# Graph message passing with layer norm and top-2 mixture of experts

A Trainium2 kernel in raw Bass, and a series of changes to it. Each change is traced through the code, then its result is given.

The kernel normalizes the node rows and multiplies them by the graph weight into `h_rows`, while a counting sort on the tensor, vector and GpSimd engines places edge records by source tile in `edges_sorted`. It then gathers `h_rows` by edge and sums the results into `acc` through PSUM, with `pick` matrices built on the vector engine. A router takes the two best experts per node in turns of `LANES` tiles, and GpSimd scatters each row, packed as fp16 high and low halves plus four note words, into per-expert regions of `expert_in`. An expert loop reads blocks of 256 rows, runs both weight layers, gates the result and adds it to `out` with accumulating indirect DMAs. Large buffers such as `recs`, `work`, `rows` and `acc` are reused from phase to phase, and explicit semaphore counts order all engines and DMAs.

## The inputs

The reference program's inputs, by name, type and shape:

~~~text
x: float32 [12500, 256]
src: int32 [200000]
dst: int32 [200000]
edge_weight: float32 [200000]
L0_gnn_weight: float32 [256, 256]
L0_gnn_b: float32 [256]
L0_ffn_gamma: float32 [256]
L0_ffn_beta: float32 [256]
L0_ffn_Wr: float32 [256, 8]
L0_ffn_br: float32 [8]
L0_ffn_W1: float32 [8, 256, 512]
L0_ffn_b1: float32 [8, 512]
L0_ffn_W2: float32 [8, 512, 256]
L0_ffn_b2: float32 [8, 256]
~~~

## The kernel

This version passes the check below. Parts that the changes do not touch are left out, as marked.

~~~python
from contextlib import ExitStack
import concourse.bass as bass
from concourse import mybir
F32 = mybir.dt.float32
I32 = mybir.dt.int32
U32 = mybir.dt.uint32
BF16 = mybir.dt.bfloat16
F16 = mybir.dt.float16
ALU = mybir.AluOpType
ACT = mybir.ActivationFunctionType
AX_X = mybir.AxisListType.X
P = 128
NODES, D = 12500, 256
EDGES = 200000
EXPERTS, HID = 8, 512
EPS = 1e-5
NT = -(-NODES // P)
TAIL = NODES - (NT - 1) * P
KD, KH = D // P, HID // P
PER = 16
COLS = NT * PER
assert COLS * P >= EDGES
LAST = EDGES - (P - 1) * COLS
assert 0 < LAST <= COLS
BINS = NT + 1
GRP = 4
GRPS = PER // GRP
CHAINS = 2 * GRP
STEPS = -(-((EDGES + NT * (P - 1)) // P) // (2 * PER)) * 2
SLOTT = STEPS * PER
NSLOT = SLOTT * P
FAR = 1 << 20
BEYOND = float(1 << 25)
EROWS = 2 * P
NE = (2 * NODES + EXPERTS * (EROWS - 1)) // EROWS
NE += NE % 2
FILLS = 16
ECAP = (-(-NODES // EROWS) + 1) * EROWS
ZERO_AT = EXPERTS * ECAP
LANES = 7
TURNS = NT // LANES
assert TURNS * LANES == NT and TURNS % 2 == 0
HL = 2 * D
NOTE = 4
ROW = HL // 2 + NOTE
WSCALE = 64.0
HUGE = 3.0e38
def done(steps, name, i):
    return i * len(steps) + steps.index(name) + 1
def rounds(eng, n, body):
    body(0)
    with eng.Fori(1, n - 1) as i:
        body(i)
    body(n - 1)
def is_first(i):
    return isinstance(i, int) and i == 0
def is_last(i, n):
    return isinstance(i, int) and i == n - 1
LN_DVE = ("stats", "aggr", "rstd", "norm")
LN_ACT = ("std", "nT", "h")
LN_PE = ("nT", "h")
POS = ("int", "row", "col", "addr", "rec")
RT_DVE = ("stats", "aggr", "rstd", "scaled", "xn")
RT_ACT = ("std", "high")
TOP = ("logits", "max1", "equal1", "number1", "first1", "hot1", "masked",
       "max2", "equal2", "number2", "first2", "hot2", "chosen")
PLACE = ("slot", "taken", "own", "sum", "int")
GATES = ("node", "next", "first", "total", "gate1", "gate2")
EX_PE = ("up_a", "up_b", "down")
EX_ACT = ("gelu_a", "gelu_b")
EX_DVE = ("high_a", "low_a", "high_b", "low_b", "y", "gated")
def gnn_moe(nc, x, src, dst, edge_weight, gw, gb, gamma, beta, wr, br, w1, b1, w2, b2, out):
    h_rows = nc.dram_tensor("h_rows", (NT * P, D), F32).ap()
    edges_sorted = nc.dram_tensor("edges_sorted", (NSLOT, 4), I32).ap()
    expert_in = nc.dram_tensor("expert_in", (ZERO_AT + EROWS, ROW), I32).ap()
    with ExitStack() as ctx:
        def sb(name, shape, dt=F32):
            return ctx.enter_context(nc.sbuf_tensor(name, shape, dt))
        def sem(name):
            return ctx.enter_context(nc.semaphore(name))
        def sem2(name):
            return [sem(f"{name}{i}") for i in range(2)]
        acc = sb("acc", [P, NT, D])
        flat = acc[:, :, :].rearrange("p t d -> p (t d)")
        wsize = EXPERTS * KD * HID // 2
        w1h, w1l = (flat[:, k * wsize:(k + 1) * wsize].bitcast(F16)
                    .rearrange("p (e k n) -> p e k n", e=EXPERTS, k=KD) for k in range(2))
        w2h, w2l = (flat[:, k * wsize:(k + 1) * wsize].bitcast(F16)
                    .rearrange("p (e k n) -> p e k n", e=EXPERTS, k=KH) for k in range(2, 4))
        b2_sb = flat[:, 4 * wsize:4 * wsize + EXPERTS * D].rearrange("p (e n) -> p e n", e=EXPERTS)
        assert 4 * wsize + EXPERTS * D <= NT * D
        recs = sb("recs", [P, COLS, 4], I32)
        recs_f = recs[:, :, :].bitcast(F32)
        bins16 = sb("bins16", [P, COLS], BF16)
        src_sb, dst_sb = (flat[:, k * COLS:(k + 1) * COLS].bitcast(I32) for k in range(2))
        ew_sb = flat[:, 2 * COLS:3 * COLS]
        ramp_i = flat[:, 3 * COLS:3 * COLS + SLOTT].bitcast(I32)
        late = recs_f.rearrange("p t w -> p (t w)")
        y_rt = late[:, 0:2 * LANES * D].rearrange("p (b s n) -> p b s n", b=2, s=LANES)
        xnT_rt = late[:, 2 * LANES * D:3 * LANES * D].rearrange("p (s n) -> p s n", s=LANES)
        stats_at = 3 * LANES * D
        mv_x1 = late[:, stats_at:stats_at + 2 * NT].rearrange("p (t w) -> p t w", w=2)
        std_x1, rstd_x1, shift_x1 = (late[:, stats_at + k * NT:stats_at + (k + 1) * NT] for k in range(2, 5))
        ended = late[0:1, stats_at:stats_at + NE * EXPERTS].rearrange("p (j e) -> p j e", e=EXPERTS)
        ex_xT = late[:, 0:4 * EROWS].bitcast(F16).rearrange("p (s n) -> p s n", s=2)
        ex_hh, ex_hl = (late[:, 4 * EROWS * (1 + k):4 * EROWS * (2 + k)].bitcast(F16)
                        .rearrange("p (s n) -> p s n", s=2) for k in range(2))
        ex_row = late[:, 12 * EROWS:12 * EROWS + 4 * ROW].rearrange("p (s h n) -> p s h n", s=2, h=2)
        ex_words, ex_x = (late[:, 12 * EROWS:12 * EROWS + 4 * ROW].bitcast(dt)
                          .rearrange("p (s h n) -> p s h n", s=2, h=2) for dt in (I32, F16))
        assert 12 * EROWS + 4 * ROW <= stats_at
        fill = sb("fill", [P, SLOTT // FILLS, 4], I32)
        fill_f = fill[:, :, :].bitcast(F32)
        ramp = sb("ramp", [P, SLOTT])
        past = sb("past", [P, SLOTT], BF16)
        empty = sb("empty", [P, EROWS // P, ROW], I32)
        tri = sb("tri", [P, P], BF16)
        rest = sb("rest", [P, P], BF16)
        ones = sb("ones", [P, P], BF16)
        onesf = sb("onesf", [P, P])
        ident = sb("ident", [P, P])
        ident16 = sb("ident16", [P, P], F16)
        valid = sb("valid", [P, 1])
        eps = sb("eps", [P, 1])
        gw_sb = sb("gw_sb", [P, KD, D])
        gb_sb = sb("gb_sb", [P, D])
        gamma_sb = sb("gamma_sb", [P, D])
        beta_sb = sb("beta_sb", [P, D])
        wr_sb = sb("wr_sb", [P, KD, EXPERTS])
        br_sb = sb("br_sb", [P, EXPERTS])
        work = sb("work", [P, 4 * KD * HID])
        one_hots = BINS * PER // 2
        hot = work[:, 0:2 * one_hots].bitcast(BF16).rearrange("p (s b c) -> p s b c", s=2, b=BINS)
        numbers = work[:, 2 * one_hots:3 * one_hots].bitcast(BF16).rearrange("p (b c) -> p b c", b=BINS)
        prod = work[:, 3 * one_hots:3 * one_hots + 2 * BINS * GRP].rearrange("p (s b c) -> p s b c", s=2, b=BINS)
        w_in = work[:, :].rearrange("p (b w n) -> p b w n", b=2, w=2)
        rows = sb("rows", [P, PER, D])
        rows_flat = rows[:, :, :].rearrange("p k d -> p (k d)")
        pairs = rows_flat[:, 0:2 * LANES * ROW].bitcast(F16).rearrange("p (b s n) -> p b s n", b=2, s=LANES)
        notes = rows_flat[:, 0:2 * LANES * ROW].rearrange("p (b s n) -> p b s n", b=2, s=LANES)[:, :, :, D:ROW]
        row_words = rows_flat[:, 0:2 * LANES * ROW].bitcast(I32).rearrange("p (b s n) -> p b s n", b=2, s=LANES)
        ex_h = rows_flat[:, 0:8 * EROWS].rearrange("p (s n) -> p s n", s=2)
        ex_y = rows_flat[:, 8 * EROWS:12 * EROWS].rearrange("p (s h n) -> p s h n", s=2, h=2)
        totals, base = (rows_flat[:, k * CHAINS * BINS:(k + 1) * CHAINS * BINS]
                        .rearrange("p (c b) -> p c b", c=CHAINS) for k in range(2))
        binsum = sb("binsum", [P, BINS])
        bintile_i = sb("bintile_i", [P, BINS], I32)
        bintile = sb("bintile", [P, BINS])
        binend = sb("binend", [P, BINS])
        endcol = sb("endcol", [P, 1])
        tile_bin = sb("tile_bin", [1, SLOTT], I32)
        pos = sb("pos", [P, 2, PER])
        pos_i = sb("pos_i", [P, 2, PER], I32)
        pos_row = sb("pos_row", [P, 2, PER], I32)
        pos_col = sb("pos_col", [P, 2, PER], I32)
        addr = sb("addr", [P, 2, PER], I32)
        rec_out = sb("rec_out", [P, 2, PER, 4], I32)
        xin = sb("xin", [P, 2, D])
        stats = sb("stats", [P, 2, 6])
# ... lines 160 to 164 left out
        h_out = sb("h_out", [P, 2, D])
        rec_in = sb("rec_in", [P, 2, PER, 4], I32)
        rec_in_f = rec_in[:, :, :, :].bitcast(F32)
        pick = sb("pick", [P, 4, P])
# ... lines 169 to 179 left out
        first = sb("first", [P, 2, LANES])
        node = sb("node", [P, LANES])
        chosen = sb("chosen", [P, LANES + 1, EXPERTS], BF16)
        slot = sb("slot", [P, LANES, EXPERTS])
        own = sb("own", [P, 2, LANES, EXPERTS])
        own_slot = sb("own_slot", [P, 2, LANES])
        taken = sb("taken", [P, EXPERTS])
        taken_i = sb("taken_i", [1, EXPERTS], I32)
        slot_st = sb("slot_st", [P, 2, 2, LANES], I32)
        note = sb("note", [P, 2, 2, NOTE])
        is_top = sb("is_top", [P, 2, 2])
        gate_top = sb("gate_top", [P, 2, 2])
# ... lines 192 to 205 left out
        bank = [ctx.enter_context(nc.psum_tensor(f"bank{i}", [P, 512], F32)) for i in range(8)]
        NG = GRP * BINS
        assert NG <= 512
        def counts(b):
            return bank[b][:, 0:NG].rearrange("p (b c) -> p b c", c=GRP)
        def hot_of(sub, gidx):
            return hot[:, sub, :, GRP * gidx:GRP * gidx + GRP]
# ... lines 213 to 244 left out
        def held(eng, which, s, value):
            eng.wait_ge(s, value)
            eng.sem_inc(s_held[which], 1)
        def loads(eng, ap, top):
            return nc.values_load_multi_w_load_instructions(
                ap, engines=(eng.engine,), min_val=0, max_val=top, skip_runtime_bounds_check_because="a table of the program's own")[1]
        x_rows = x
        NP_ = NT // 2
# ... lines 253 to 256 left out
        def _(sp):
            def spread(ap, dst_sb, s):
                full = (P - 1) * COLS
                sp.dma_start(dst_sb[0:P - 1, :], ap[0:full].rearrange("(p t) -> p t", t=COLS)).then_inc(s, 16)
                sp.dma_start(dst_sb[P - 1:P, 0:LAST], ap[full:EDGES].rearrange("(p t) -> p t", p=1)).then_inc(s, 16)
# ... lines 262 to 268 left out
            for ap, t in ((gb, gb_sb), (gamma, gamma_sb), (beta, beta_sb), (br, br_sb)):
                sp.dma_start(t[:, :], ap.partition_broadcast(P)).then_inc(s_par, 16)
            sp.wait_ge(s_zero, 2)
            part = SLOTT // FILLS
            grid = edges_sorted.rearrange("(p t) w -> p t w", p=P)
            for k in range(FILLS):
                sp.dma_start(grid[:, k * part:(k + 1) * part, :], fill[:, :, :]).then_inc(s_fill, 16)
            sp.dma_start(expert_in[ZERO_AT:ZERO_AT + EROWS, :].rearrange("(p t) d -> p (t d)", p=P),
                         empty[:, :, :].rearrange("p t d -> p (t d)")).then_inc(s_zeroed, 16)
            def node_tile(i):
                for sub in range(2):
# ... lines 280 to 291 left out
            def sorted_step(i):
                for sub in range(2):
                    step = 2 * i + sub
                    if not is_first(i):
                        sp.wait_ge(s_sum, PER * (step - 1))
                    sp.dma_start(rec_in[:, sub, :, :],
                                 grid[:, bass.ds(step * PER, PER), :]).then_inc(s_recin[sub], 16)
# ... lines 299 to 301 left out
            for k in range(LANES):
                n = min(TURNS, NT - 1 - k * TURNS)
                sp.dma_start(out_grid[:, k * TURNS:k * TURNS + n, :],
                             acc[:, k * TURNS:k * TURNS + n, :]).then_inc(s_x1st, 16)
            sp.dma_start(out[(NT - 1) * P:NODES, :], acc[0:TAIL, NT - 1, :]).then_inc(s_x1st, 16)
            sp.wait_ge(s_tail, 1)
            tails = loads(sp, taken_i[0:1, :], ZERO_AT - EROWS)
            for e in range(EXPERTS):
                sp.dma_start(expert_in[bass.ds(tails[e], EROWS), :].rearrange("(p t) d -> p (t d)", p=P),
                             empty[:, :, :].rearrange("p t d -> p (t d)")).then_inc(s_zeroed, 16)
            for b in range(2):
                sp.wait_ge(s_disp[b], 32 * LANES * (TURNS // 2))
# ... lines 314 to 316 left out
            def load_rows(i, sub):
                block_at = loads(sp, tile_block[0:1, bass.ds(2 * i + sub, 1)], ZERO_AT // EROWS)[0]
                sp.dma_start(ex_words[:, sub], in_grid[:, bass.ds(block_at, 1), :, :]
                             .rearrange("p a h d -> p (a h) d")).then_inc(s_exin[sub], 16)
            for sub in range(2):
                load_rows(0, sub)
            def expert_step(i):
                if not is_last(i, NE // 2):
                    for sub in range(2):
                        sp.wait_ge(s_exT_pe[sub], i + 1)
                        sp.wait_ge(s_note[sub], i + 1)
                        load_rows(i + 1, sub)
            rounds(sp, NE // 2, expert_step)
        @block.gpsimd
        def _(pool):
            g = nc.gpsimd
            g.iota(ramp_i, [[1, SLOTT]], base=0, channel_multiplier=0).then_inc(s_const, 1)
            g.iota(numbers[:, :, :], [[1, BINS], [0, PER]], base=0, channel_multiplier=0,
                   allow_small_or_imprecise_dtypes=True).then_inc(s_numbers, 1)
            g.memset(tri[:, :], 1.0).then_inc(s_const, 1)
            g.memset(rest[:, :], 1.0).then_inc(s_const, 1)
# ... lines 338 to 346 left out
            g.affine_select(out=valid[:, :], in_=valid[:, :], compare_op=ALU.is_ge, fill=0.0, base=TAIL - 1,
                            pattern=[[0, 1]], channel_multiplier=-1).then_inc(s_const, 1)
            g.iota(node[:, :], [[P, LANES]], base=0, channel_multiplier=1,
                   allow_small_or_imprecise_dtypes=True).then_inc(s_numbers, 1)
            pool.wait_ge(s_fill, 16 * FILLS)
            def scatter_step(i):
                for sub in range(2):
                    held(pool, "pool", s_pos, done(POS, "rec", 2 * i + sub))
                    for k in range(PER):
                        pool.indirect_dma_start(
                            out=edges_sorted[:, :],
                            out_offset=bass.IndirectOffsetOnAxis(ap=addr[:, sub, k:k + 1], axis=0),
                            in_=rec_out[:, sub, k, :], in_offset=None,
                            bounds_check=NSLOT - 1, oob_is_err=False).then_inc(s_scat[sub], 16)
            rounds(pool, NP_, scatter_step)
# ... lines 362 to 364 left out
            def gather_step(i):
                for sub in range(2):
                    step = 2 * i + sub
                    held(pool, "pool", s_recin[sub], 16 * (i + 1))
                    for k in range(PER):
                        if k % 4 == 0 and not (is_first(i) and sub == 0):
                            held(pool, "pool", s_sum, PER * step - PER + k + 4)
                        pool.indirect_dma_start(
                            out=rows[:, k, :], out_offset=None, in_=h_rows[:, :],
                            in_offset=bass.IndirectOffsetOnAxis(ap=rec_in[:, sub, k, 0:1], axis=0),
                            bounds_check=NODES - 1, oob_is_err=False).then_inc(s_row[k], 16)
            rounds(pool, STEPS // 2, gather_step)
            def dispatch_turns(i):
                for b in range(2):
                    turn = 2 * i + b
                    held(pool, "pool", s_low, turn + 1)
                    held(pool, "pool", s_gates, done(GATES, "gate2", turn))
                    for k in range(LANES):
                        n = TAIL if is_last(i, TURNS // 2) and b and k == LANES - 1 else P
                        for c in range(2):
                            pool.indirect_dma_start(
                                out=expert_in[:, :],
                                out_offset=bass.IndirectOffsetOnAxis(ap=slot_st[0:n, b, c, k:k + 1], axis=0),
                                in_=row_words[0:n, b, k, :], in_offset=None,
                                bounds_check=ZERO_AT - 1, oob_is_err=False).then_inc(s_disp[b], 16)
            rounds(pool, TURNS // 2, dispatch_turns)
            pool.wait_ge(s_x1st, 16 * (LANES + 1))
            def add_step(i):
                for sub in range(2):
                    held(pool, "pool", s_ex_dve[sub], done(EX_DVE, "gated", i))
                    if sub:
                        held(pool, "pool", s_exst[0], 32 * (i + 1))
                    elif not is_first(i):
                        held(pool, "pool", s_exst[1], 32 * i)
                    for h in range(2):
                        pool.indirect_dma_start(
                            out=out[:, :], out_offset=bass.IndirectOffsetOnAxis(ap=node_st[:, sub, h:h + 1], axis=0),
                            in_=ex_y[:, sub, h, :], in_offset=None, compute_op=ALU.add,
                            bounds_check=NODES - 1, oob_is_err=False).then_inc(s_exst[sub], 16)
            rounds(pool, NE // 2, add_step)
            for sub in range(2):
# ... lines 406 to 411 left out
            def hist_step(i):
                for sub in range(2):
                    pe.wait_ge(s_hot, 2 * i + sub + 1)
                    for gidx in range(GRPS):
                        last = mm(counts(gidx % 2), ones[:, :], hot_of(sub, gidx),
                                  start=is_first(i) and sub == 0 and gidx < 2,
                                  stop=is_last(i, NP_) and sub == 1 and gidx >= GRPS - 2, skip_group_check=True)
                    last.then_inc(s_hist, 1)
# ... lines 420 to 432 left out
            def rank(t, sub, gidx):
                if gidx == 0:
                    pe.wait_ge(s_hot, t + (NT + 1))
                mm(counts(gidx % 2), tri[:, :], hot_of(sub, gidx), start=False, stop=False,
                   skip_group_check=True).then_inc(s_rank, 1)
            def count(t, sub, gidx):
                pe.wait_ge(s_read, GRPS * t + gidx + 1)
                mm(counts(gidx % 2), rest[:, :], hot_of(sub, gidx), start=False, stop=False,
                   skip_group_check=True).then_inc(s_count, 1)
            def ln_T(i, sub):
                pe.wait_ge(s_ln_dve[sub], done(LN_DVE, "norm", i))
                for k in range(KD):
                    last = nc.tensor.transpose(bank[2 + sub][:, k * P:(k + 1) * P],
                                               normed[:, sub, k * P:(k + 1) * P], ident[:, :])
                last.then_inc(s_ln_pe[sub], 1)
            def ln_h(i, sub):
                pe.wait_ge(s_ln_act[sub], done(LN_ACT, "nT", i))
                for k in range(KD):
                    last = mm(bank[4 + sub][:, 0:D], normedT[:, sub, k * P:(k + 1) * P], gw_sb[:, k, :],
                              start=(k == 0), stop=(k == KD - 1))
                last.then_inc(s_ln_pe[sub], 1)
# ... lines 454 to 517 left out
            def pairs_mm(dst_ap, left, right, first, last_one):
                for n, (a, b) in enumerate(((0, 0), (0, 1), (1, 0))):
                    ins = mm(dst_ap, left[a], right[b], start=first and n == 0, stop=last_one and n == 2,
                             skip_group_check=True)
                return ins
# ... lines 523 to 560 left out
        def _(act):
            a = nc.scalar
            act.wait_ge(s_made, 7)
            def std_of(sub, s, wait_sem, value):
                act.wait_ge(wait_sem, value)
                a.activation(std[:, sub, :], mv[:, sub, 1:2], ACT.Sqrt, bias=eps[:, 0:1]).then_inc(s, 1)
# ... lines 567 to 569 left out
                def take_T(sub):
                    act.wait_ge(s_ln_pe[sub], done(LN_PE, "nT", i))
                    a.copy(normedT[:, sub, :], bank[2 + sub][:, 0:D]).then_inc(s_ln_act[sub], 1)
                def take_h(sub):
                    if not is_first(i):
                        act.wait_ge(s_hst[sub], 16 * i)
                    act.wait_ge(s_ln_pe[sub], done(LN_PE, "h", i))
                    a.copy(h_out[:, sub, :], bank[4 + sub][:, 0:D]).then_inc(s_ln_act[sub], 1)
# ... lines 578 to 584 left out
            def load_weights(e):
                act.dma_start(w_in[:, e % 2, 0, :].rearrange("p (k n) -> p k n", k=KD),
                              w1[e].rearrange("(k p) n -> p k n", p=P)).then_inc(s_win[e % 2], 16)
                act.dma_start(w_in[:, e % 2, 1, :].rearrange("p (k n) -> p k n", k=KH),
                              w2[e].rearrange("(k p) n -> p k n", p=P)).then_inc(s_win[e % 2], 16)
            def high_weights(e):
                act.wait_ge(s_win[e % 2], 32 * (e // 2 + 1))
                for n, t in enumerate((w1h, w2h)):
                    a.activation(t[:, e].rearrange("p k n -> p (k n)"), w_in[:, e % 2, n, :], ACT.Copy,
                                 scale=WSCALE).then_inc(s_whigh, 1)
            def next_weights(e):
                high_weights(e)
                if e + 2 < EXPERTS:
                    act.wait_ge(s_wlow, 2 * e + 2)
                    load_weights(e + 2)
# ... lines 600 to 605 left out
            def y_of(turn, b):
                for k in range(LANES):
                    at = LANES * turn + k
                    a.activation(y_rt[:, b, k, :], acc[:, bass.ds(at, 1), :].rearrange("p a d -> p (a d)"),
                                 ACT.Identity, bias=shift_x1[:, bass.ds(at, 1)],
                                 scale=rstd_x1[:, bass.ds(at, 1)]).then_inc(s_y, 1)
            def ratio_of(turn):
                act.wait_ge(s_less, turn + 1)
                a.activation(ratio[:, :], less[:, :], ACT.Exp).then_inc(s_ratio, 1)
            y_of(0, 0)
            def router_turns(i):
                for b in range(2):
# ... lines 618 to 628 left out
                    act.wait_ge(s_rt_dve, done(RT_DVE, "xn", turn))
                    a.copy(pairs[:, b, :, 0:D], y_rt[:, b]).then_inc(s_rt_act, 1)
                    for k in range(0, LANES, 2):
                        n = min(2, LANES - k)
# ... lines 633 to 649 left out
            def take_xT(i):
                for sub in range(2):
                    act.wait_ge(s_exT_pe[sub], i + 1)
                    a.copy(ex_xT[:, sub, :], bank[4 * sub][:, :].bitcast(F16)).then_inc(s_exT_act[sub], 1)
            take_xT(0)
            def expert_step(i):
                exp = loads(act, tile_expert[0:1, bass.ds(2 * i, 2)], EXPERTS - 1)
                for sub in range(2):
                    for half in range(2):
                        held(act, "act", s_ex_pe[sub], done(EX_PE, ("up_a", "up_b")[half], i))
                        for c in range(2 * half, 2 * half + 2):
                            last = a.activation(ex_h[:, sub, c * EROWS:(c + 1) * EROWS],
                                                bank[4 * sub + 1 + half][:, c % 2 * EROWS:(c % 2 + 1) * EROWS],
                                                ACT.Gelu, bias=b1T[:, bass.ds(exp[sub] * KH + c, 1)],
                                                scale=1.0 / WSCALE)
# ... lines 665 to 669 left out
        def _(dve):
            v = nc.vector
            link_count = [0]
            def link(ins, s=s_mid):
                link_count[0] += 1
                ins.then_inc(s, 1)
                dve.wait_ge(s, link_count[0])
            v.memset(src_sb[:, :], NT * P).then_inc(s_made, 1)
            v.memset(dst_sb[:, :], 0).then_inc(s_made, 1)
            v.memset(ew_sb[:, :], 0.0).then_inc(s_made, 1)
            v.memset(ones[:, :], 1.0).then_inc(s_made, 1)
            v.memset(onesf[:, :], 1.0).then_inc(s_made, 1)
            v.memset(eps[:, :], EPS).then_inc(s_made, 1)
            v.memset(xin[:, :, :], 0.0).then_inc(s_made, 1)
            v.memset(chosen[:, :, :], 0.0)
            link(v.memset(fill[:, :, :], 0))
            v.memset(fill_f[:, :, 1], 2.0 * P)
            v.memset(fill[:, :, 0], FAR).then_inc(s_zero, 1)
            link(v.memset(empty[:, :, :], 0))
            v.memset(empty[:, :, :].bitcast(F32)[:, :, D:D + 1], float(FAR)).then_inc(s_zero, 1)
            dve.wait_ge(s_const, 1)
            link(v.tensor_copy(ramp[:, :], ramp_i))
            dve.wait_ge(s_src, 32)
            link(v.tensor_scalar(ramp_i[:, 0:COLS], src_sb[:, :], 7, None, ALU.arith_shift_right))
            v.tensor_copy(bins16[:, :], ramp_i[:, 0:COLS]).then_inc(s_recs, 1)
            link(v.tensor_scalar(src_sb[:, :], src_sb[:, :], P - 1, None, ALU.bitwise_and))
            v.tensor_copy(recs_f[:, :, 1], src_sb[:, :]).then_inc(s_recs, 1)
            dve.wait_ge(s_edge, 64)
            v.tensor_copy(recs[:, :, 0], dst_sb[:, :]).then_inc(s_recs, 1)
            v.tensor_copy(recs_f[:, :, 2], ew_sb[:, :]).then_inc(s_recs, 1)
            v.memset(recs[:, :, 3], 0).then_inc(s_recs, 1)
            dve.wait_ge(s_recs, 5)
            link(v.tensor_scalar(em8[:, :], ramp[:, 0:EXPERTS], float(EXPERTS), None, ALU.subtract))
            dve.wait_ge(s_const, 9)
            link(v.tensor_copy(ident16[:, :], ident[:, :]))
            v.sem_inc(s_cleared, 1)
            dve.wait_ge(s_par, 16 * 6)
            dve.wait_ge(s_numbers, 2)
            def one_hot(t, sub):
                cols = bins16[:, bass.ds(PER * t, PER)].unsqueeze(1).broadcast_to([P, BINS, PER])
                v.tensor_tensor(hot[:, sub, :, :], numbers[:, :, :], cols, ALU.is_equal).then_inc(s_hot, 1)
            def hist_step(i):
                for sub in range(2):
                    if not is_first(i):
                        dve.wait_ge(s_hist, 2 * i + sub - 1)
                    one_hot(2 * i + sub, sub)
            rounds(dve, NP_, hist_step)
            dve.wait_ge(s_hist, NT)
            for b in range(2):
                link(v.tensor_copy(totals[:, GRP * b:GRP * b + GRP, :], counts(b).rearrange("p b c -> p c b")))
            link(v.tensor_reduce(binsum[:, :], totals[:, :, :].rearrange("p c b -> p b c"), AX_X, ALU.add))
            link(v.tensor_scalar(binsum[:, :], binsum[:, :], float(P - 1), None, ALU.add))
            link(v.tensor_copy(bintile_i[:, :], binsum[:, :]))
            link(v.tensor_scalar(bintile_i[:, :], bintile_i[:, :], 7, None, ALU.arith_shift_right))
            link(v.tensor_copy(bintile[:, :], bintile_i[:, :]))
            link(v.tensor_tensor_scan(binend[:, :], onesf[:, 0:BINS], bintile[:, :], 0.0, ALU.mult, ALU.add))
            v.sem_inc(s_ends, 1)
            link(v.tensor_tensor(binsum[:, :], binend[:, :], bintile[:, :], ALU.subtract))
            link(v.tensor_scalar(base[:, 0, :], binsum[:, :], float(P), None, ALU.mult))
            for c in range(1, CHAINS):
                link(v.tensor_tensor(base[:, c, :], base[:, c - 1, :], totals[:, c - 1, :], ALU.add))
# ... lines 731 to 733 left out
            link(v.tensor_copy(endcol[0:NT, :], bank[2][0:NT, 0:1]))
            v.tensor_scalar(past[0:NT, :], ramp[0:NT, :], endcol[0:NT, 0:1], None, ALU.is_ge).then_inc(s_past, 1)
            quarter = SLOTT // 4
            for q in range(4):
                dve.wait_ge(s_tbl, 4)
                v.tensor_scalar(tile_bin[0:1, q * quarter:(q + 1) * quarter], bank[3 + q][0:1, 0:quarter],
                                float(NT - 1), None, ALU.min).then_inc(s_tbl, 1)
            dve.wait_ge(s_based, 2)
            v.memset(rows[:, :, :], 0.0).then_inc(s_cleared, 1)
            def positions(i, sub):
# ... lines 744 to 746 left out
                dve.wait_ge(s_pos, done(POS, "int", t))
                v.tensor_scalar(pos_row[:, sub, :], pos_i[:, sub, :], P - 1, None, ALU.bitwise_and).then_inc(s_pos, 1)
                v.tensor_scalar(pos_col[:, sub, :], pos_i[:, sub, :], 7, None, ALU.arith_shift_right).then_inc(s_pos, 1)
                dve.wait_ge(s_pos, done(POS, "col", t))
                if not is_first(i):
                    dve.wait_ge(s_scat[sub], 16 * PER * i)
                v.scalar_tensor_tensor(out=addr[:, sub, :], in0=pos_row[:, sub, :], scalar=float(SLOTT),
                                       in1=pos_col[:, sub, :], op0=ALU.mult, op1=ALU.add).then_inc(s_pos, 1)
                v.tensor_copy(rec_out[:, sub, :, :], recs[:, bass.ds(PER * t, PER), :]).then_inc(s_pos, 1)
            def held_aggr(s, sub, value):
                held(dve, "dve", s, value)
                v.bn_aggr(mv[:, sub, :], stats[:, sub, :]).then_inc(s, 1)
# ... lines 759 to 791 left out
            def make_pick(i, sub, k):
                n = PER * (2 * i + sub) + k
                if k == 0:
                    dve.wait_ge(s_recin[sub], 16 * (i + 1))
                if not (is_first(i) and sub == 0 and k < 4):
                    dve.wait_ge(s_sum, n - 3)
                v.tensor_scalar(pick[:, k % 4, :], ramp[:, 0:P], rec_in_f[:, sub, k, 1:2],
                                rec_in_f[:, sub, k, 2:3], ALU.is_equal, ALU.mult).then_inc(s_pick, 1)
            def add_sum(i, sub, k, where):
                n = PER * (2 * i + sub) + k
                place = acc[:, bass.ds(where, 1), :].rearrange("p a d -> p (a d)")
                dve.wait_ge(s_sum, n + 1)
                if not (is_first(i) and sub == 0 and k == 0):
                    dve.wait_ge(s_acc, n)
                v.tensor_tensor(place, place, bank[k % 4][:, 0:D], ALU.add).then_inc(s_acc, 1)
# ... lines 807 to 832 left out
            v.sem_inc(s_scale, 1)
            link(v.tensor_scalar(taken[:, :], em8[:, :], float(EXPERTS), float(ECAP), ALU.add, ALU.mult))
            dve.wait_ge(s_stdx, 1)
            link(v.reciprocal(rstd_x1[:, :], std_x1[:, :]))
            v.scalar_tensor_tensor(out=shift_x1[:, :], in0=mv_x1[:, :, 0], scalar=-1.0, in1=rstd_x1[:, :],
                                   op0=ALU.mult, op1=ALU.mult).then_inc(s_scale, 1)
            def over_experts(ap):
                return ap.unsqueeze(2).broadcast_to([P, LANES, EXPERTS])
            def over_lanes(ap):
                return ap.unsqueeze(1).broadcast_to([P, LANES, EXPERTS])
            def low_parts(turn, b):
                dve.wait_ge(s_rt_act, done(RT_ACT, "high", turn))
                v.tensor_tensor(pairs[:, b, :, D:HL], y_rt[:, b], pairs[:, b, :, 0:D], ALU.subtract).then_inc(s_low, 1)
            def top_two(turn, last_turn):
                def top(name, ins):
                    ins.then_inc(s_top, 1)
                    dve.wait_ge(s_top, done(TOP, name, turn))
                def largest(c, values):
                    n = c + 1
                    top(f"max{n}", v.tensor_reduce(vals[:, c, :], values, AX_X, ALU.max))
                    top(f"equal{n}", v.tensor_tensor(hots[:, c], values, over_experts(vals[:, c, :]), ALU.is_equal))
                    top(f"number{n}", v.tensor_tensor(hots[:, c], hots[:, c], over_lanes(em8[:, :]), ALU.mult))
                    top(f"first{n}", v.tensor_reduce(first[:, c, :], hots[:, c], AX_X, ALU.min))
                    top(f"hot{n}", v.tensor_tensor(hots[:, c], over_lanes(em8[:, :]), over_experts(first[:, c, :]),
                                                   ALU.is_equal))
# ... lines 858 to 865 left out
                if last_turn:
                    v.tensor_scalar(hots[:, :, LANES - 1, :], hots[:, :, LANES - 1, :], valid[:, 0:1], None,
                                    ALU.mult).then_inc(s_valid, 1)
                    dve.wait_ge(s_valid, 1)
                v.tensor_tensor(chosen[:, 0:LANES, :], hots[:, 0], hots[:, 1], ALU.add).then_inc(s_top, 1)
                v.tensor_tensor(less[:, :], vals[:, 1, :], vals[:, 0, :], ALU.subtract).then_inc(s_less, 1)
            def places(turn, b, earlier):
                def place(name, ins):
                    ins.then_inc(s_place, 1)
                    dve.wait_ge(s_place, done(PLACE, name, turn))
                dve.wait_ge(s_prefix, turn + 1)
                counted = bank[5][:, 0:(LANES + 1) * EXPERTS].rearrange("p (t e) -> p t e", e=EXPERTS)
                place("slot", v.tensor_tensor(slot[:, :, :], counted[:, 0:LANES, :], over_lanes(taken[:, :]), ALU.add))
                v.tensor_tensor(taken[:, :], taken[:, :], counted[:, LANES, :], ALU.add).then_inc(s_place, 1)
                place("own", v.tensor_tensor(own[:, :, :, :], hots[:, :, :, :],
                                             slot[:, :, :].unsqueeze(1).broadcast_to([P, 2, LANES, EXPERTS]), ALU.mult))
                place("sum", v.tensor_reduce(own_slot[:, :, :], own[:, :, :, :], AX_X, ALU.add))
                if earlier is not None:
                    held(dve, "dve", s_disp[b], 32 * LANES * earlier)
                v.tensor_copy(slot_st[:, b], own_slot[:, :, :]).then_inc(s_place, 1)
                v.tensor_copy(notes[:, b, :, 0], node[:, :]).then_inc(s_gates, 1)
                v.tensor_scalar(node[:, :], node[:, :], float(LANES * P), None, ALU.add).then_inc(s_gates, 1)
                v.tensor_copy(notes[:, b, :, 1], first[:, 0, :]).then_inc(s_gates, 1)
                dve.wait_ge(s_ratio, turn + 1)
                v.tensor_scalar(total[:, :], ratio[:, :], 1.0, None, ALU.add).then_inc(s_gates, 1)
                dve.wait_ge(s_gates, done(GATES, "total", turn))
                v.reciprocal(notes[:, b, :, 2], total[:, :]).then_inc(s_gates, 1)
                dve.wait_ge(s_gates, done(GATES, "gate1", turn))
                v.tensor_tensor(notes[:, b, :, 3], notes[:, b, :, 2], ratio[:, :], ALU.mult).then_inc(s_gates, 1)
            def low_weights(e):
                for n, (high, low) in enumerate(((w1h, w1l), (w2h, w2l))):
                    dve.wait_ge(s_whigh, 2 * e + n + 1)
                    v.scalar_tensor_tensor(out=low[:, e].rearrange("p k n -> p (k n)"), in0=w_in[:, e % 2, n, :],
                                           scalar=WSCALE, in1=high[:, e].rearrange("p k n -> p (k n)"),
                                           op0=ALU.mult, op1=ALU.subtract).then_inc(s_wlow, 1)
            def router_turns(i):
                for b in range(2):
                    turn = 2 * i + b
                    first_turn = is_first(i) and b == 0
                    def lanes(one):
                        for k in range(LANES):
                            last = one(k)
                        last.then_inc(s_rt_dve, 1)
                    def stats_of(k):
                        dve.wait_ge(s_y, LANES * turn + k + 1)
                        return v.bn_stats(stats_rt[:, k, :], y_rt[:, b, k, :])
# ... lines 912 to 927 left out
                    if not first_turn:
                        if is_first(i):
                            earlier = None
                        elif b == 0:
                            earlier = None if isinstance(i, int) and i == 1 else i - 1
                        else:
                            earlier = i
# ... lines 935 to 949 left out
            v.tensor_copy(taken_i[:, :], taken[0:1, :]).then_inc(s_tail, 1)
            link(v.tensor_scalar(gap[:, :], em8[:, :], float(EXPERTS), float(ECAP), ALU.add, ALU.mult))
            link(v.tensor_tensor(count[:, :], taken[:, :], gap[:, :], ALU.subtract))
            link(v.tensor_scalar(count[:, :], count[:, :], float(EROWS - 1), None, ALU.add))
            link(v.tensor_copy(etile_i[:, :], count[:, :]))
            link(v.tensor_scalar(etile_i[:, :], etile_i[:, :], 8, None, ALU.arith_shift_right))
            link(v.tensor_copy(etile[:, :], etile_i[:, :]))
            link(v.tensor_tensor_scan(eend[:, :], onesf[:, 0:EXPERTS], etile[:, :], 0.0, ALU.mult, ALU.add))
# ... lines 958 to 960 left out
            link(v.tensor_reduce(tile_sum[:, :], ended, AX_X, ALU.add))
            link(v.tensor_scalar(tile_expert[:, :], tile_sum[:, :], float(EXPERTS - 1), None, ALU.min))
            link(v.tensor_scalar(gap[:, :], etile[:, :], -1.0, float(ECAP // EROWS), ALU.mult, ALU.add))
            link(v.tensor_tensor(ended, ended, gap[0:1, :].unsqueeze(1).broadcast_to([1, NE, EXPERTS]), ALU.mult))
            link(v.tensor_reduce(tile_sum[:, :], ended, AX_X, ALU.add))
            link(v.tensor_tensor(tile_sum[:, :], tile_sum[:, :], steps, ALU.add))
            link(v.tensor_scalar(tile_block[:, :], tile_sum[:, :], float(ZERO_AT // EROWS), None, ALU.min))
            v.sem_inc(s_etab, 1)
            for e in range(4, EXPERTS):
                low_weights(e)
            dve.wait_ge(s_wlow, 2 * EXPERTS)
            dve.wait_ge(s_b2, 16)
            dve.wait_ge(s_etab, 1)
            def expert_step(i):
                exp = loads(dve, tile_expert[0:1, bass.ds(2 * i, 2)], EXPERTS - 1)
                for sub in range(2):
                    dve.wait_ge(s_exin[sub], 16 * (i + 1))
                    v.tensor_copy(note[:, sub], ex_row[:, sub, :, D:ROW]).then_inc(s_note[sub], 1)
                    dve.wait_ge(s_note[sub], i + 1)
                    v.tensor_scalar(is_top[:, sub, :], note[:, sub, :, 1], em8[:, bass.ds(exp[sub], 1)], None,
                                    ALU.is_equal).then_inc(s_pass, 1)
                dve.wait_ge(s_pass, 4 * i + 2)
                v.tensor_tensor(gate_top[:, :, :], is_top[:, :, :], note[:, :, :, 2], ALU.mult).then_inc(s_pass, 1)
                v.scalar_tensor_tensor(out=gate_second[:, :, :], in0=is_top[:, :, :], scalar=1.0, in1=note[:, :, :, 3],
                                       op0=ALU.subtract, op1=ALU.mult).then_inc(s_pass, 1)
                dve.wait_ge(s_pass, 4 * i + 4)
                v.tensor_tensor(gate[:, :, :], gate_top[:, :, :], gate_second[:, :, :], ALU.subtract)
                for sub in range(2):
                    for half in range(2):
                        part = slice(half * 2 * EROWS, (half + 1) * 2 * EROWS)
                        dve.wait_ge(s_ex_act[sub], done(EX_ACT, ("gelu_a", "gelu_b")[half], i))
                        v.tensor_copy(ex_hh[:, sub, part], ex_h[:, sub, part]).then_inc(s_ex_dve[sub], 1)
                        dve.wait_ge(s_ex_dve[sub], done(EX_DVE, ("high_a", "high_b")[half], i))
                        v.tensor_tensor(ex_hl[:, sub, part], ex_h[:, sub, part], ex_hh[:, sub, part],
                                        ALU.subtract).then_inc(s_ex_dve[sub], 1)
                for sub in range(2):
                    if not is_first(i):
                        held(dve, "dve", s_exst[sub], 32 * i)
                    dve.wait_ge(s_ex_pe[sub], done(EX_PE, "down", i))
                    v.scalar_tensor_tensor(
                        out=ex_y[:, sub], in0=bank[4 * sub + 3][:, :].rearrange("p (h n) -> p h n", h=2),
                        scalar=1.0 / WSCALE, in1=b2_sb[:, bass.ds(exp[sub], 1), :].broadcast_to([P, 2, D]),
                        op0=ALU.mult, op1=ALU.add).then_inc(s_ex_dve[sub], 1)
                    v.tensor_copy(node_st[:, sub, :], note[:, sub, :, 0])
                    dve.wait_ge(s_ex_dve[sub], done(EX_DVE, "y", i))
                    for h in range(2):
                        last = v.tensor_scalar(ex_y[:, sub, h, :], ex_y[:, sub, h, :], gate[:, sub, h:h + 1], None,
                                               ALU.mult)
                    last.then_inc(s_ex_dve[sub], 1)
            rounds(dve, NE // 2, expert_step)
_INS = ['x', 'src', 'dst', 'edge_weight', 'L0_gnn_weight', 'L0_gnn_b', 'L0_ffn_gamma', 'L0_ffn_beta',
        'L0_ffn_Wr', 'L0_ffn_br', 'L0_ffn_W1', 'L0_ffn_b1', 'L0_ffn_W2', 'L0_ffn_b2']
def kernel(**inputs):
    import numpy as _np
    import concourse.bacc as _bacc
    from concourse import mybir as _mybir
# ... lines 1017 to 1019 left out
    for name in _INS:
        a = _np.ascontiguousarray(inputs[name])
        arrays[f"in_{name}_dram"] = a
        args.append(nc.dram_tensor(f"in_{name}_dram", a.shape, _mybir.dt.from_np(a.dtype), kind="ExternalInput").ap())
    args.append(nc.dram_tensor("out_0_dram", (NODES, D), _mybir.dt.float32, kind="ExternalOutput").ap())
# ... lines 1025 to 1028 left out
~~~

## The check

Each version is built for the chip and then run in the instruction-level simulator with its race detector on. The run must end, and the outputs must be finite and agree with the reference within bounds. A version can fail by a data race (a PSUM bank conflict among them), a semaphore race, a deadlock, NaN or inf, wrong values, a read of memory that it has not written, or a refusal by the build. The simulator fills memory that was never written with NaN and refuses most reads of bytes that still belong to an earlier tile.

## Change 1, to the kernel above

~~~diff
--- before.py
+++ after.py
@@ -704,7 +704,7 @@
             link(v.tensor_copy(ident16[:, :], ident[:, :]))
             v.sem_inc(s_cleared, 1)
             dve.wait_ge(s_par, 16 * 6)
-            dve.wait_ge(s_numbers, 2)
+            dve.wait_ge(s_numbers, 1)
             def one_hot(t, sub):
                 cols = bins16[:, bass.ds(PER * t, PER)].unsqueeze(1).broadcast_to([P, BINS, PER])
                 v.tensor_tensor(hot[:, sub, :, :], numbers[:, :, :], cols, ALU.is_equal).then_inc(s_hot, 1)
@@ -883,7 +883,8 @@
                 if earlier is not None:
                     held(dve, "dve", s_disp[b], 32 * LANES * earlier)
                 v.tensor_copy(slot_st[:, b], own_slot[:, :, :]).then_inc(s_place, 1)
-                v.tensor_copy(notes[:, b, :, 0], node[:, :]).then_inc(s_gates, 1)
+                note_i = notes[:, b].bitcast(I32)
+                v.tensor_copy(note_i[:, :, 0], node[:, :]).then_inc(s_gates, 1)
                 v.tensor_scalar(node[:, :], node[:, :], float(LANES * P), None, ALU.add).then_inc(s_gates, 1)
                 v.tensor_copy(notes[:, b, :, 1], first[:, 0, :]).then_inc(s_gates, 1)
                 dve.wait_ge(s_ratio, turn + 1)
~~~

The change lowers the vector engine's wait on `s_numbers` from 2 to 1 and writes the node number into `notes` through an int32 view. Two things are to be checked: whether the `iota` into `node` is ordered before the first read of `node` in `places`, and whether `expert_step` reads word 0 of `note` in the format in which `places` writes it.

Pool raises `s_numbers` twice: with the `iota` into `numbers`, and later, after the `affine_select` on `valid`, with the `iota` into `node`. `dve.wait_ge(s_numbers, 1)` is met by the first alone. The Trainium skill's "GPSIMD Engine Reference" says that completion gates only what waits on that instruction's semaphore, and that consecutive Pool instructions are no barrier between the Q7 cores. Pool's later work in this kernel is only waits, semaphore increments and indirect DMAs, and it does not vouch for `node`. On the first turn `places` waits on `s_prefix` and `s_place` before it reads `node[:, :]`, and neither count contains the `iota`. That read is unordered after the write: a data race on `node`.

`expert_step` copies the words `D:ROW` into fp32 `note` and converts `note[:, sub, :, 0]` from fp32 into `node_st`. `places` now stores an int32. The bits of an integer from 1 to 12499 read as an fp32 subnormal, which converts to index 0. This second fault would misplace expert rows, but `expert_step` follows every turn of `places`, so the race is met first.

Verdict: it fails with a data race.

Result: the version failed with a data race.

~~~text
RaceCondition: Single-core race (core 0)
READ(node) without proper synchronization with prior op WRITE(node) which is Pool instruction #16, but this READ is only synchronized with Pool instructions through #15.
Prior Instruction I-341 :  PL Iota out=[dt.float32@node_set:[[7, 128], [1, 7]]] pattern=[[128, 7]] base=0 channel_multiplier=1  update:S[s_numbers]++1
Current Instruction I-6568 : DVE TensorCopy out=[dt.int32@rows_set+256:[[4096, 128], [260, 7]]] in=[dt.float32@node_set:[[7, 128], [1, 7]]]  update:S[s_gates]++1
~~~

## Change 2, to the kernel above

~~~diff
--- before.py
+++ after.py
@@ -975,7 +975,7 @@
                 exp = loads(dve, tile_expert[0:1, bass.ds(2 * i, 2)], EXPERTS - 1)
                 for sub in range(2):
                     dve.wait_ge(s_exin[sub], 16 * (i + 1))
-                    v.tensor_copy(note[:, sub], ex_row[:, sub, :, D:ROW]).then_inc(s_note[sub], 1)
+                    v.tensor_copy(note[:, sub], ex_row[:, sub, :, D:D + NOTE]).then_inc(s_note[sub], 1)
                     dve.wait_ge(s_note[sub], i + 1)
                     v.tensor_scalar(is_top[:, sub, :], note[:, sub, :, 1], em8[:, bass.ds(exp[sub], 1)], None,
                                     ALU.is_equal).then_inc(s_pass, 1)
@@ -1001,7 +1001,7 @@
                         out=ex_y[:, sub], in0=bank[4 * sub + 3][:, :].rearrange("p (h n) -> p h n", h=2),
                         scalar=1.0 / WSCALE, in1=b2_sb[:, bass.ds(exp[sub], 1), :].broadcast_to([P, 2, D]),
                         op0=ALU.mult, op1=ALU.add).then_inc(s_ex_dve[sub], 1)
-                    v.tensor_copy(node_st[:, sub, :], note[:, sub, :, 0])
+                    v.tensor_copy(node_st[:, sub, :], note[:, sub, :, 0].bitcast(I32))
                     dve.wait_ge(s_ex_dve[sub], done(EX_DVE, "y", i))
                     for h in range(2):
                         last = v.tensor_scalar(ex_y[:, sub, h, :], ex_y[:, sub, h, :], gate[:, sub, h:h + 1], None,
~~~

The change spells the slice of `ex_row` copied into `note` as `D:D + NOTE`, and reads word 0 of `note` through an int32 view when filling `node_st`. Two things are to be checked: whether `D:D + NOTE` covers exactly the note words of each row, and whether `node_st` receives the node numbers that `add_step` needs as indices.

`ROW` is `HL // 2 + NOTE` = 256 + 4 = 260, and `D + NOTE` is also 256 + 4 = 260. The slice `D:D + NOTE` names words 256 to 259, the same four as `D:ROW`, and the rows of `note` hold `NOTE` = 4 words. The first place holds.

`places` writes word 0 by `v.tensor_copy(notes[:, b, :, 0], node[:, :])`. Both `notes` and `node` are fp32, so node 1 is stored as 1.0. `dispatch_turns` moves the row as int32 words without changing a bit, and the copy into `note` is fp32 to fp32.

The changed line takes those bits as an integer. 1.0 is 0x3F800000, which is 1065353216, and every larger node number gives a larger integer. `add_step` checks indices with `bounds_check=NODES - 1, oob_is_err=False`, a limit of 12499, so these rows are dropped without an error. Only node 0, whose bits are zero, keeps its index. For nodes 1 to 12499 `out` keeps the copy of `acc` without any expert term: wrong values.

Verdict: it gives wrong values.

Result: the version gave wrong values.

~~~text
output 0 (12500, 256): relative error 9.403e-01 (under 2e-2 is asked for); farthest at (2839, 195): -1.3355704545974731 for -54.99098205566406
~~~

## Change 3, to the kernel above

~~~diff
--- before.py
+++ after.py
@@ -385,7 +385,7 @@
                             pool.indirect_dma_start(
                                 out=expert_in[:, :],
                                 out_offset=bass.IndirectOffsetOnAxis(ap=slot_st[0:n, b, c, k:k + 1], axis=0),
-                                in_=row_words[0:n, b, k, :], in_offset=None,
+                                in_=pairs[0:n, b, k, :], in_offset=None,
                                 bounds_check=ZERO_AT - 1, oob_is_err=False).then_inc(s_disp[b], 16)
             rounds(pool, TURNS // 2, dispatch_turns)
             pool.wait_ge(s_x1st, 16 * (LANES + 1))
@@ -685,8 +685,8 @@
             link(v.memset(fill[:, :, :], 0))
             v.memset(fill_f[:, :, 1], 2.0 * P)
             v.memset(fill[:, :, 0], FAR).then_inc(s_zero, 1)
-            link(v.memset(empty[:, :, :], 0))
-            v.memset(empty[:, :, :].bitcast(F32)[:, :, D:D + 1], float(FAR)).then_inc(s_zero, 1)
+            link(v.memset(empty[:, :, :], 0.0))
+            v.memset(empty[:, :, :].bitcast(I32)[:, :, D:D + 1], FAR).then_inc(s_zero, 1)
             dve.wait_ge(s_const, 1)
             link(v.tensor_copy(ramp[:, :], ramp_i))
             dve.wait_ge(s_src, 32)
~~~

The change makes `dispatch_turns` send rows from `pairs` instead of `row_words`, and fills column `D` of `empty` with `FAR` through an int32 view. Two things are to be checked: whether the source of that scatter matches a row of `expert_in` in element type and count, and whether the word stored in `empty` gives padding rows an out-of-range index in `node_st`.

`row_words` and `pairs` view the same bytes of `rows_flat`: a row is 260 int32 words or 520 fp16 values. A row of `expert_in` is `ROW` = 260 in `I32`. By the Trainium skill's "DMA: Bandwidth & Descriptors", a DMA from GpSimd may cast, so each fp16 value becomes one int32 word, and 520 words starting at row r fill rows r and r + 1.

`places` forms `slot` from `taken` plus a running count, so nodes choosing one expert get consecutive rows. Two neighbours with the same choice `c` in one lane go out in one DMA and both write row r + 1. No semaphore wait can stand between two writes of one DMA, so this is a data race on `expert_in`.

`empty` now holds the integer 1 << 20 in word `D`. `expert_step` reads that word as fp32, a subnormal, which gives index 0, inside `NODES - 1`. The gate words are zero, yet index 0 is then repeated within accumulating DMAs. This second fault acts in `add_step`, after `dispatch_turns`, so the race is met first.

Verdict: it fails with a data race.

Result: the version failed with a data race.

~~~text
RaceCondition: Single-core race (core 0)
WRITE(expert_in) without proper synchronization with prior op WRITE(expert_in) that updates None to 16, but this WRITE only waited on None >= 0. Both are SDMA packets (numbered per (queue, engine) ring, over the whole run, in the order their producers registered them): prior is packet #3233 on SWDGE queue 0 (qPoolDynamic) engine 0; current is packet #3234 on SWDGE queue 0 (qPoolDynamic) engine 0: same ring (engine 0), but no packet from #3233 up to (not including) #3234 carries DMB or WB, and a bit on the later packet itself orders nothing before it. Remedy: DMB or WB on the earlier packet (or [cut]
[cut]
~~~
